# A change to a kernel

A Trainium2 kernel in raw Bass. Each change is traced through the code before it is run; then its result is given, and at the end why.

## The inputs

From the reference program:

~~~python
kernel_name = 'mk_xattn_ffn_d4_seqx_r8_6f6f52'
~~~

The reference program's inputs, by name, type and shape:

~~~text
x: float32 [4, 256, 256]
ctx_2048: float32 [4, 256, 256]
mask_BxSx4224_bf0: bool [4, 256, 528]
L0_xattn_Wq: float32 [256, 256]
L0_xattn_Wk: float32 [64, 256]
L0_xattn_Wv: float32 [64, 256]
L0_xattn_Wfc: float32 [256, 256]
L0_xattn_bfc: float32 [256]
L0_ffn_gate_w: float32 [256, 8]
L0_ffn_w1: float32 [8, 256, 128]
L0_ffn_b1: float32 [8, 128]
L0_ffn_w2: float32 [8, 128, 256]
L0_ffn_b2: float32 [8, 256]
L0_ffn_shared_w1: float32 [256, 256]
L0_ffn_shared_b1: float32 [256]
L0_ffn_shared_w2: float32 [256, 256]
L0_ffn_shared_b2: float32 [256]
L1_xattn_wq: float32 [256, 256]
L1_xattn_wk: float32 [256, 256]
L1_xattn_wv: float32 [256, 256]
L1_xattn_wo: float32 [256, 256]
L1_ffn_w1: float32 [1024, 256]
L1_ffn_w2: float32 [256, 1024]
L2_xattn_Wq: float32 [256, 256]
L2_xattn_Wk: float32 [256, 256]
L2_xattn_Wv: float32 [256, 256]
L2_ffn_W_fc: float32 [1024, 256]
L2_ffn_W_proj: float32 [256, 1024]
L3_xattn_Wq: float32 [256, 256]
L3_xattn_bq: float32 [256]
L3_xattn_Wkv: float32 [256, 512]
L3_xattn_bkv: float32 [512]
L3_xattn_Wp: float32 [256, 256]
L3_xattn_bp: float32 [256]
L3_ffn_router_w: float32 [256, 8]
L3_ffn_w1: float32 [8, 256, 1024]
L3_ffn_w2: float32 [8, 512, 256]
L3_ffn_w_gate: float32 [256, 1024]
L3_ffn_w_up: float32 [256, 1024]
L3_ffn_w_down: float32 [1024, 256]
~~~

## The kernel

This version passes the check below. Parts that the changes do not touch are left out, as marked.

~~~python
from contextlib import ExitStack
import numpy as np
import concourse.bass as bass
from concourse import mybir
F32 = mybir.dt.float32
BF16 = mybir.dt.bfloat16
I16 = mybir.dt.int16
U32 = mybir.dt.uint32
I32 = mybir.dt.int32
ACT = mybir.ActivationFunctionType
ALU = mybir.AluOpType
AX = mybir.AxisListType
P = 128
BATCH, SEQ, D = 4, 256, 256
TOK = BATCH * SEQ
NT = TOK // P
NC = D // P
HALF = TOK // 2
PARTS = 3
MAGIC = 1.5 * 2.0 ** 23
LN_EPS = 1e-5
class Core:
    def __init__(self, nc, ctx):
        self.nc, self.ctx, self.serial, self.used = nc, ctx, 0, []
# ... lines 25 to 32 left out
        self.identb = self.sb(ctx, "identb", [P, P], BF16)
        self.iota8 = self.sb(ctx, "iota8", [P, 8], F32)
        self.PS = ctx.enter_context(nc.psum_tensor("PS", [P, 8, 512], F32))
        self.out_stored = nc.alloc_semaphore("out_stored")
    def sb(self, ctx, name, shape, dt):
        self.serial += 1
        return ctx.enter_context(self.nc.sbuf_tensor(f"sb_{name}_{self.serial}", shape, dt))
# ... lines 40 to 69 left out
    def bank(self, b):
        return self.PS[:, b, :]
    def bank_bf16(self, b):
        return self.PS[:, b, :].bitcast(BF16)
# ... lines 74 to 80 left out
def setup(core, dram):
    nc = core.nc
    loaded, zeroed, made, iota_done = (core.sem(n) for n in ("loaded", "zeroed", "made", "iota_done"))
    with ExitStack() as ctx:
        iota_i = core.sb(ctx, "iota_i", [P, 8], I32)
        with nc.Block() as block:
# ... lines 87 to 98 left out
            def _(dve):
                dve.wait_ge(made, 1)
                dve.tensor_copy(core.identb[:, :], core.identf[:, :])
                dve.wait_ge(iota_done, 1)
                dve.tensor_copy(core.iota8[:, :], iota_i[:, :])
def project_tokens(pe, core, src, Wm, C, first_bank, tiles):
    for t in tiles:
        b, o = first_bank + t // 2, (t % 2) * D
        for c in range(NC):
            ins = pe.matmul(core.PS[:, b, o:o + C], src[:, c, t * P:(t + 1) * P], Wm[:, c, :],
                            start=(c == 0), stop=(c == NC - 1))
    return ins
def layer_norm(core, weights, ahead=None):
# ... lines 112 to 114 left out
    with ExitStack() as ctx:
# ... lines 116 to 121 left out
        def features(half, c):
            return core.XT[:, c, half * HALF:(half + 1) * HALF], core.bank(2 * half + c)
        with nc.Block() as block:
            @block.sync
            def _(sp):
                for dst, src in weights:
                    sp.dma_start(dst, src).then_inc(loaded, 16)
# ... lines 129 to 146 left out
            def _(act):
# ... lines 148 to 153 left out
                for half in range(2):
                    dst, src = features(half, 0)
                    act.wait_ge(transposed, 2 * half + 1)
                    act.activation(dst, src, ACT.Copy)
            @block.vector
            def _(dve):
# ... lines 160 to 174 left out
                for half in range(2):
                    dst, src = features(half, 1)
                    dve.wait_ge(transposed, 2 * half + 2)
                    dve.tensor_copy(dst, src)
def out_project(core, Wo, bias_dram):
# ... lines 180 to 182 left out
    with ExitStack() as ctx:
        BB = core.sb(ctx, "bias_all", [P, D], F32)
        with nc.Block() as block:
# ... lines 186 to 208 left out
            def _(act):
                for half in range(2):
                    act.wait_ge(transposed, 2 * half + 1)
                    act.activation(core.XT[:, 0, half * HALF:(half + 1) * HALF], core.bank(2 * half),
                                   ACT.Copy).then_inc(evacuated, 1)
            @block.vector
            def _(dve):
                for half in range(2):
                    dve.wait_ge(transposed, 2 * half + 2)
                    dve.tensor_copy(core.XT[:, 1, half * HALF:(half + 1) * HALF],
                                    core.bank(2 * half + 1)).then_inc(start, 1)
# ... lines 220 to 228 left out
def split_store(core, jobs):
    nc = core.nc
    units = []
    for i in range(PARTS):
        for n, (src, C, parts, store) in enumerate(jobs):
# ... lines 234 to 239 left out
    RING = 6
    stored = [core.sem(f"stored{i}") for i in range(RING)]
    with ExitStack() as ctx:
        PT, R = {}, {}
# ... lines 244 to 247 left out
        with nc.Block() as block:
            @block.scalar
            def _(act):
                for n in split_jobs:
                    act.activation(PT[n][:, 0], jobs[n][0], ACT.Copy).then_inc(high, 1)
                for k, n in enumerate(split_jobs):
                    act.wait_ge(rest, k + 1)
                    act.activation(PT[n][:, 1], R[n][:, :, :], ACT.Copy).then_inc(middle, 1)
                for u in range(0, len(units), 2):
# ... lines 257 to 260 left out
                    act.activation(TB[0:m, u % RING, :], core.bank_bf16(u % 8)[0:m, :],
                                   ACT.Copy).then_inc(ev_a, 1)
            @block.vector
            def _(dve):
# ... lines 265 to 270 left out
                for u in range(1, len(units), 2):
# ... lines 272 to 275 left out
                    dve.tensor_copy(TB[0:m, u % RING, :], core.bank_bf16(u % 8)[0:m, :]).then_inc(ev_v, 1)
            @block.tensor
            def _(pe):
                for u, (n, i, c, m, store) in enumerate(units):
                    if n in split_jobs:
                        k = split_jobs.index(n)
                        pe.wait_ge((high, middle, low)[i], k + 1)
                        src = PT[n][:, i]
                    else:
                        src = jobs[n][0]
                    if u >= 8:
                        pe.wait_ge((ev_a, ev_v)[u % 2], (u - 8) // 2 + 1)
                    for t in range(NT):
                        ins = pe.transpose(core.bank_bf16(u % 8)[0:m, t * P:(t + 1) * P],
                                           src[:, t, c * P:c * P + m], core.identb[:, :])
# ... lines 291 to 298 left out
def attention_l0(core, Wq, Wk, Wv, VE, q8, k8, ones_dram, scale, prefetch):
    nc = core.nc
    KD, GROUPS, PER, R8, RING, AHEAD = 64, 8, 4, 8, 4, 20
    PR = PARTS * R8
    RK, ROWS, LOW = 96, P, 64
    units = [("k", 0, KD, th) for th in range(2)] + [("q", c, P, th) for c in range(NC) for th in range(2)]
    NU = len(units)
# ... lines 306 to 308 left out
    ERING, MIX_LAG = 4, 2
# ... lines 310 to 327 left out
    names = ("projected", "v_projected", "high", "rest", "middle", "low", "stored_q0", "stored_q1",
             "padded", "cleared", "ones", "v_out", "k_ones", "prefetched", "max_scored", "maxed", "split", "max_turned", "max_out",
             "scored", "exped", "mixed", "summed", "turned", "inverted", "normed")
    (projected, v_projected, high, rest, middle, low, stored_q0, stored_q1,
     padded, cleared, ones, v_out, k_ones, prefetched, max_scored, maxed, split, max_turned, max_out,
     scored, exped, mixed, summed, turned, inverted, normed) = (core.sem(n) for n in names)
    q_in, k_in = ([core.sem(f"{n}{i}") for i in range(RING)] for n in ("q_in", "k_in"))
    stored_k = [core.sem(f"stored_k{i}") for i in range(PARTS)]
    m_in = [[core.sem(f"m_in{i}_{h}") for h in range(2)] for i in range(RING)]
    with ExitStack() as ctx:
# ... lines 338 to 340 left out
        Q = core.sb(ctx, "Q", [P, RING, PER * TOK], BF16)
        K = core.sb(ctx, "K", [P, RING, TOK], BF16)
# ... lines 343 to 346 left out
        E = core.sb(ctx, "E", [P, ERING, PER, SEQ], F32)
# ... lines 348 to 353 left out
        with nc.Block() as block:
            @block.sync
            def _(sp):
                def store_q(c, i, done, stored):
                    sp.wait_ge(done, 4 + 2 * c)
                    sp.dma_start(q8[32 * c:32 * c + 32, i], QP[:, c, i, :]).then_inc(stored, 16)
                def load_q(g, r):
                    sp.dma_start(Q[PR * r:PR * (r + 1), g % RING, :],
                                 q8[R8 * g:R8 * (g + 1)].rearrange("d i j t -> (d i) (j t)")
                                 ).then_inc(q_in[g % RING], 16)
                def load_k(g, r):
                    sp.dma_start(K[PR * r:PR * (r + 1), g % RING, :],
                                 k8[R8 * g:R8 * (g + 1), r].unsqueeze(1).to_broadcast([R8, PARTS, TOK])
                                 ).then_inc(k_in[g % RING], 16)
                def load(g):
                    if g >= RING:
                        sp.wait_ge(scored, STEPS * (g - RING + 1))
                    for r in range(PARTS):
                        load_k(g, r)
                        load_q(g, r)
                def load_max(n):
                    g, h = n // 2, n % 2
                    sp.wait_ge(max_out, n + 1)
                    for i in range(PARTS):
# ... lines 378 to 388 stand in the diff
                    load_k(0, i)
                sp.wait_ge(stored_q0, 16 * PARTS)
                for r in range(PARTS):
                    load_q(0, r)
                for i, done in enumerate((high, middle, low)):
                    store_q(1, i, done, stored_q1)
                load(1)
                load(2)
                load(3)
                sp.wait_ge(stored_q1, 16 * PARTS)
                for n in range(HALVES):
                    load_max(n)
                    g = n // 2
                    if n % 2 and g >= 1:
                        if g + RING - 1 < GROUPS:
                            load(g + RING - 1)
                        for dst, src in prefetch[g - 1::GROUPS - 1]:
                            sp.dma_start(dst, src).then_inc(prefetched, 16)
                sp.wait_ge(prefetched, 16 * len(prefetch))
            @block.tensor
            def _(pe):
                def wait_shared(event):
                    n = place_of[event]
                    if n >= 3:
                        kind, i = shared[n - 3]
                        pe.wait_ge({"max": maxed, "turn_max": max_out, "turn": normed}[kind], i + 1)
                def max_scores(m):
                    g, b, j = m // MAXES, m % MAXES // PER, m % PER
                    if m % MAXES == 0:
                        pe.wait_ge(q_in[g % RING], 16 * PARTS * (g // RING + 1))
                        pe.wait_ge(k_in[g % RING], 16 * PARTS * (g // RING + 1))
                    wait_shared(("max", m))
                    for i in range(2):
                        t = 2 * b + i
                        ins = pe.matmul(core.PS[:, shared_bank(("max", m)), i * SEQ:(i + 1) * SEQ],
                                        Q[0:RK, g % RING, j * TOK + t * P:j * TOK + (t + 1) * P],
                                        K[0:RK, g % RING, b * SEQ:(b + 1) * SEQ], start=True, stop=True)
                    ins.then_inc(max_scored, 1)
                def turn_max(n):
                    pe.wait_ge(split, n + 1)
                    wait_shared(("turn_max", n))
                    for t in range(NT // 2):
                        ins = pe.transpose(core.bank_bf16(shared_bank(("turn_max", n)))[0:PARTS * PER, t * P:(t + 1) * P],
                                           NP[:, n % 2, t].rearrange("p i j -> p (i j)"), core.identb[:, :])
                    ins.then_inc(max_turned, 1)
                def mix(s):
                    g, b, kt = steps[s]
                    pe.wait_ge(exped, s + 1)
                    if kt == 0 and s >= 2:
                        pe.wait_ge(summed, s // 2)
                    for j in range(PER):
                        ins = pe.matmul(core.PS[32 * j:32 * j + 32, 4, 0:SEQ], VE[:, 2 * b + kt, g, :],
                                        E[:, s % ERING, j, :], start=(kt == 0), stop=(kt == 1))
# ... lines 442 to 451 left out
                for u, (name, oc, m, th) in enumerate(units):
                    Wm, src = (Wk, core.CT) if name == "k" else (Wq, core.XT)
                    for c in range(NC):
                        ins = pe.matmul(core.PS[0:m, u, :], Wm[:, c, oc * P:oc * P + m],
                                        src[:, c, th * HALF:(th + 1) * HALF], start=(c == 0), stop=(c == NC - 1))
# ... lines 457 to 469 left out
                for s, (g, b, kt) in enumerate(steps):
                    if 2 * s + AHEAD < NM_ALL:
                        max_scores(2 * s + AHEAD)
                    if s == 0:
                        pe.wait_ge(k_ones, 16)
                    if s % 4 == 0:
                        pe.wait_ge(m_in[g % RING][s % STEPS // 4], 16 * PARTS * (g // RING + 1))
                    if s >= 2:
                        pe.wait_ge(exped, s - 1)
                    keys = slice(b * SEQ + kt * P, b * SEQ + (kt + 1) * P)
                    q = Q[0:ROWS, g % RING, :].rearrange("p (j t) -> p j t", t=TOK)
                    for n in range(2):
                        ins = pe.matmul(core.bank(2 * (s % 2) + n).rearrange("p (j q) -> p j q", q=SEQ),
                                        K[0:ROWS, g % RING, keys], q[:, 2 * n:2 * n + 2, b * SEQ:(b + 1) * SEQ],
# ... lines 484 to 499 left out
            def _(pool):
                pool.memset(K[LOW:P, :, :].bitcast(F32), 0.0).then_inc(padded, 1)
                for slot in range(RING):
                    pool.memset(Q[LOW:P, slot, :].bitcast(F32), 0.0).then_inc(padded, 1)
                pool.wait_ge(padded, 1 + RING)
                pool.memset(VE[:, :, :, :], 0.0).then_inc(cleared, 1)
                pool.wait_ge(cleared, 1)
# ... lines 507 to 520 left out
            def _(act):
                def copy_max(n):
# ... lines 523 to 526 left out
                    act.activation(MT[:, h, :], core.bank_bf16(shared_bank(("turn_max", n)))[0:PARTS * PER, 0:HALF],
                                   ACT.Copy).then_inc(max_out, 1)
                def take_sum(s):
# ... lines 530 to 533 left out
                    act.activation(OS[:, g % 2, b * SEQ:(b + 1) * SEQ], core.PS[:, 4, 0:SEQ],
                                   ACT.Copy).then_inc(summed, 1)
                for n in range(NU + 1):
                    if n < NU:
                        m = units[n][2]
                        act.wait_ge(projected, n + 1)
                        act.activation(part(n, 0), core.PS[0:m, n, :], ACT.Copy).then_inc(high, 1)
                    if n >= 1:
                        u, m = n - 1, units[n - 1][2]
                        act.wait_ge(rest, u + 1)
                        act.activation(part(u, 1), R[0:m, u, :], ACT.Copy).then_inc(middle, 1)
                copy_max(0)
                copy_max(1)
                for s in range(NS):
                    act.wait_ge(scored, s + 1)
                    if s >= ERING:
                        act.wait_ge(mixed, s - ERING + 1)
                    act.activation(E[:, s % ERING].rearrange("p j q -> p (j q)"),
                                   core.PS[:, 2 * (s % 2):2 * (s % 2) + 2, :].rearrange("p b n -> p (b n)"),
                                   ACT.Exp, scale=scale).then_inc(exped, 1)
# ... lines 554 to 559 left out
            def _(dve):
                def find_max(m):
                    g, b, j = m // MAXES, m % MAXES // PER, m % PER
                    dve.wait_ge(max_scored, m + 1)
                    dve.tensor_reduce(NM[:, g, 2 * b:2 * b + 2, j:j + 1],
                                      core.bank(shared_bank(("max", m))).rearrange("p (u k) -> p u k", k=SEQ),
                                      axis=AX.X, op=ALU.max, negate=True).then_inc(maxed, 1)
                def norm(n):
                    g, half = n // 2, n % 2
                    O = core.bank(shared_bank(("turn", n))).rearrange("p (t j n) -> p t j n", j=PER, n=32)
# ... lines 570 to 572 left out
                    dve.tensor_tensor(
                        core.XN[:, 4 * half:4 * half + 4, PER * R8 * g:PER * R8 * (g + 1)].rearrange(
                            "p t (j d) -> p t j d", d=R8),
                        O[:, :, :, 0:R8], RD[:, half].unsqueeze(3).to_broadcast([P, 4, PER, R8]),
                        ALU.mult).then_inc(normed, 1)
# ... lines 578 to 595 left out
def project_l2(core, Wq, Wv, QF, KF, VE, eps):
    nc = core.nc
    copied, q_projected, v_projected, cleared, ones, squared, meaned, rooted, inverted = (core.sem(n) for n in (
        "copied", "q_projected", "v_projected", "cleared", "ones", "squared", "meaned", "rooted", "inverted"))
# ... lines 600 to 603 left out
    with ExitStack() as ctx:
        SQ = [core.sb(ctx, f"rms_sq{i}", [P, NT, D], F32) for i in range(2)]
        MS = [core.sb(ctx, f"rms_ms{i}", [P, NT * 8, 4], F32) for i in range(2)]
        with nc.Block() as block:
# ... lines 608 to 613 left out
            def _(pool):
                pool.memset(VE[:, :, :, :], 0.0).then_inc(cleared, 1)
                pool.wait_ge(cleared, 1)
                pool.memset(VE[:, :, :, 8], 1.0).then_inc(ones, 1)
            @block.scalar
            def _(act):
                for i, T in enumerate((KF, QF)):
                    if i:
                        act.wait_ge(q_projected, 1)
                        act.activation(QF, tokens(0), ACT.Copy).then_inc(copied, 1)
# ... lines 624 to 629 left out
                act.activation(VE[:, :, :, 0:8], tokens(4).rearrange("p t (h d) -> p t h d", d=8), ACT.Copy)
            @block.vector
            def _(dve):
                chain = Chain(dve, core.sem("dve_chain"))
                dve.tensor_copy(KF, tokens(4)).then_inc(copied, 1)
                for i, T in enumerate((KF, QF)):
# ... lines 636 to 642 left out
                    dve.tensor_tensor(by_head(T), by_head(T), MS[i][:, :, :].unsqueeze(3).to_broadcast(
                        [P, NT * 8, 4, 8]), ALU.mult)
def stacked_loads(sp, tail, Q, K, g, ring, qs, ks, NK, q_in, k_in):
    R8, PER = 8, 4
    RK, ROWS = PARTS * PARTS * R8, 96
    n, slot = ROWS - RK, g % ring
    sp.dma_start(Q[0:RK, slot, :],
                 qs[g].unsqueeze(0).to_broadcast([PARTS, PARTS * R8, PER * TOK])).then_inc(q_in[slot], 16)
    for j in range(PARTS):
        sp.dma_start(K[j * PARTS * R8:(j + 1) * PARTS * R8, slot, :],
                     ks[g, j * R8:(j + 1) * R8, 0:NK * TOK].unsqueeze(0).to_broadcast([PARTS, R8, NK * TOK])
                     ).then_inc(k_in[slot], 16)
    if g < ring:
        sp.dma_start(Q[RK:ROWS, slot, :].rearrange("p (j t) -> p j t", t=TOK),
                     tail[n:2 * n].unsqueeze(1).to_broadcast([n, PER, TOK])).then_inc(q_in[slot], 16)
        sp.dma_start(K[RK:ROWS, slot, :].rearrange("p (j t) -> p j t", t=TOK),
                     tail[0:n].unsqueeze(1).to_broadcast([n, NK, TOK])).then_inc(k_in[slot], 16)
def attention_8(core, qs, ks, VE, tail, scale):
    nc = core.nc
    GROUPS, PER, R8 = 8, 4, 8
    ROWS, RING = 96, 3
    ERING, MIX_LAG = 4, 2
    with ExitStack() as ctx:
        Q = core.sb(ctx, "Q", [P, RING, PER * TOK], BF16)
        K = core.sb(ctx, "K", [P, RING, PER * TOK], BF16)
        E = core.sb(ctx, "E", [P, ERING, PER, SEQ], F32)
        OS = core.sb(ctx, "OS", [P, 2, TOK], F32)
        RD = core.sb(ctx, "RD", [P, 2, 4, PER], F32)
        q_in = [core.sem(f"q_in{i}") for i in range(RING)]
        k_in = [core.sem(f"k_in{i}") for i in range(RING)]
        scored, exped, mixed, summed, turned, inverted, normed = (core.sem(n) for n in (
            "scored", "exped", "mixed", "summed", "turned", "inverted", "normed"))
        units = [(g, b, kt) for g in range(GROUPS) for b in range(BATCH) for kt in range(2)]
        LAG = 4
        with nc.Block() as block:
            @block.sync
            def _(sp):
                for g in range(GROUPS):
                    if g >= RING:
                        sp.wait_ge(scored, 2 * BATCH * (g - RING + 1))
                    stacked_loads(sp, tail, Q, K, g, RING, qs, ks, PER, q_in, k_in)
            @block.tensor
            def _(pe):
                def mix(s):
                    g, b, kt = units[s]
                    pe.wait_ge(exped, s + 1)
                    if kt == 0 and s // 2 >= 2:
                        pe.wait_ge(summed, s // 2 - 1)
                    for j in range(PER):
                        ins = pe.matmul(core.PS[32 * j:32 * j + 32, 4 + s // 2 % 2, 0:SEQ],
                                        VE[:, 2 * b + kt, PER * g + j, :],
                                        E[:, s % ERING, j, :], start=(kt == 0), stop=(kt == 1))
                    ins.then_inc(mixed, 1)
                def turn(g):
                    pe.wait_ge(summed, BATCH * (g + 1))
                    if g:
                        pe.wait_ge(normed, 2 * g)
# ... lines 700 to 705 left out
                for s, (g, b, kt) in enumerate(units):
                    if b == 0 and kt == 0:
                        pe.wait_ge(q_in[g % RING], 16 * (g // RING + 1) + 16)
                        pe.wait_ge(k_in[g % RING], 16 * PARTS * (g // RING + 1) + 16)
                    if s >= 2:
                        pe.wait_ge(exped, s - 1)
                    keys = slice(b * SEQ + kt * P, b * SEQ + (kt + 1) * P)
                    q = Q[0:ROWS, g % RING, :].rearrange("p (j t) -> p j t", t=TOK)
                    k = K[0:ROWS, g % RING, :].rearrange("p (n t) -> p n t", t=TOK)
# ... lines 715 to 720 left out
                    if s >= 8 + LAG and (s - LAG) % 8 == 0:
                        turn((s - LAG) // 8 - 1)
# ... lines 723 to 726 left out
            def _(pool):
                for g in range(GROUPS):
                    for half in range(2):
                        piece = lambda T: T[:, 4 * half:4 * half + 4, PER * R8 * g:PER * R8 * (g + 1)]
                        pool.wait_ge(normed, 2 * g + half + 1)
                        pool.tensor_tensor(piece(core.X), piece(core.X), piece(core.XN), ALU.add)
            @block.scalar
            def _(act):
                for s in range(len(units)):
                    act.wait_ge(scored, s + 1)
                    if s >= ERING:
                        act.wait_ge(mixed, s - ERING + 1)
                    act.activation(E[:, s % ERING].rearrange("p j q -> p (j q)"),
                                   core.PS[:, 2 * (s % 2):2 * (s % 2) + 2, :].rearrange("p b n -> p (b n)"),
                                   ACT.Exp, scale=scale).then_inc(exped, 1)
            @block.vector
            def _(dve):
                def norm(g):
                    for half in range(2):
                        O = core.bank(6 + half).rearrange("p (t j n) -> p t j n", j=PER, n=32)
# ... lines 747 to 749 left out
                        dve.tensor_tensor(
                            core.XN[:, 4 * half:4 * half + 4, PER * R8 * g:PER * R8 * (g + 1)].rearrange(
                                "p t (j d) -> p t j d", d=R8),
                            O[:, :, :, 0:R8], RD[:, half].unsqueeze(3).to_broadcast([P, 4, PER, R8]),
                            ALU.mult).then_inc(normed, 1)
# ... lines 755 to 764 left out
def moe_gelu(core, ctx, W1, W2, B1, B2, GW):
# ... lines 766 to 771 left out
    NU = len(units)
# ... lines 773 to 781 left out
    with nc.Block() as block:
        @block.tensor
        def _(pe):
# ... lines 785 to 800 left out
            for u, (e, th) in enumerate(units):
                if u >= 4:
                    pe.wait_ge(acted, u - 3)
                for c in range(NC):
                    ins = pe.matmul(core.bank(u % 4), W1[:, c, e * P:(e + 1) * P],
# ... lines 806 to 821 left out
        def _(act):
            act.wait_ge(diff, 1)
            act.activation(EG[:, :], DF[:, :], ACT.Exp).then_inc(ex, 1)
            for u, (e, th) in enumerate(units):
# ... lines 826 to 828 left out
                act.activation(H[:, u % 2, :], core.bank(u % 4), ACT.Gelu, bias=B1[:, e:e + 1]).then_inc(acted, 1)
# ... lines 830 to 888 left out
    BEFORE = core.sb(ctx, "before", [P, P], F32)
# ... lines 890 to 974 left out
def moe_silu(core, ctx, W1, WGU, WD, GW, xs, ys, out):
# ... lines 976 to 982 left out
    NU = len(units)
# ... lines 984 to 993 left out
        core.sem(n) for n in ("scattered", "x_turned", "x_out", "up", "silued", "hidden", "h_turned", "h_out",
                              "down", "y_out", "merged"))
# ... lines 996 to 998 left out
    with nc.Block() as block:
# ... lines 1000 to 1091 left out
        def _(act):
            act_route(act)
            for n in range(NU + 1):
                if n < NU:
# ... lines 1096 to 1098 left out
                    act.activation(H[:, n % 2, :], core.bank(2 * (n % 2)), ACT.Silu).then_inc(silued, 1)
# ... lines 1100 to 1148 left out
def attention_l1(core, dram, Wq, Wk, Wv, Wo):
    nc = core.nc
    scale = 1.0 / np.sqrt(D).item()
    with ExitStack() as ctx:
# ... lines 1153 to 1159 left out
        ET = core.sb(ctx, "l1_ET", [P, 2, 4, P], F32)
# ... lines 1161 to 1165 left out
        with nc.Block() as block:
# ... lines 1167 to 1200 left out
            def _(act):
                for n, dst, src in copies():
                    if n % 2 == 0:
                        act.wait_ge(projected, n + 1)
                        act.activation(dst, src, ACT.Copy).then_inc(copied_a, 1)
            @block.vector
            def _(dve):
                for n, dst, src in copies():
                    if n % 2 == 1:
                        dve.wait_ge(projected, n + 1)
                        dve.tensor_copy(dst, src).then_inc(copied_v, 1)
        scored, maxed, biased, exped, inverted, normed, turned, turned_out, mixed, mixed_out, projected, added = (
            core.sem(n) for n in ("scored", "maxed", "biased", "exped", "inverted", "normed", "turned", "turned_out",
                                  "mixed", "mixed_out", "projected", "added"))
        with nc.Block() as block:
            @block.tensor
            def _(pe):
                def scores(t):
                    b = t // 2
                    if t >= 2:
                        pe.wait_ge(exped, t - 1)
# ... lines 1222 to 1227 left out
                def turn(t):
                    pe.wait_ge(normed, t + 1)
# ... lines 1230 to 1265 left out
            def _(act):
                for t in range(NT + 2):
                    if t < NT:
                        act.wait_ge(biased, t + 1)
                        if t >= 2:
                            act.wait_ge(normed, t - 1)
                        act.activation(E[:, t % 2, :], core.bank(t % 2), ACT.Exp, bias=NB[:, t:t + 1], scale=scale,
                                       accum_out=ZS[:, t:t + 1]).then_inc(exped, 1)
                    if 1 <= t < NT + 1:
# ... lines 1275 to 1278 left out
                        act.activation(ET[:, u % 2].rearrange("p k q -> p (k q)"), core.bank(2 + u % 2),
                                       ACT.Copy).then_inc(turned_out, 1)
            @block.vector
            def _(dve):
# ... lines 1283 to 1291 left out
                for t in range(NT + 3):
                    if t < NT:
                        dve.wait_ge(scored, t + 1)
                        dve.reduce_max(NM[:, t:t + 1], core.bank(t % 2), axis=AX.X).then_inc(maxed, 1)
                        dve.wait_ge(maxed, t + 1)
                        dve.tensor_scalar(NB[:, t:t + 1], NM[:, t:t + 1], -scale, None, ALU.mult).then_inc(biased, 1)
                        dve.wait_ge(exped, t + 1)
# ... lines 1299 to 1302 left out
                        dve.tensor_scalar(EN[:, t % 2, :], E[:, t % 2, :], RZ[:, t:t + 1], None,
                                          ALU.mult).then_inc(normed, 1)
# ... lines 1305 to 1308 left out
def ffn_ternary(core, W1, W2):
# ... lines 1310 to 1312 left out
    with ExitStack() as ctx:
# ... lines 1314 to 1346 left out
        with nc.Block() as block:
            @block.scalar
            def _(act):
# ... lines 1350 to 1361 left out
                for c in range(NC):
                    act.wait_ge(turned, c + 1)
                    act.activation(XQT[:, c, :], core.bank_bf16(1 + c), ACT.Copy)
            @block.tensor
            def _(pe):
# ... lines 1367 to 1370 left out
                for c in range(NC):
                    for t in range(NT):
                        ins = pe.transpose(core.bank_bf16(1 + c)[:, t * P:(t + 1) * P],
                                           XQ[:, t, c * P:(c + 1) * P], core.identb[:, :])
# ... lines 1375 to 1401 left out
        with nc.Block() as block:
            @block.tensor
            def _(pe):
                for t in range(NT):
                    if t >= 2:
                        pe.wait_ge(once, t - 1)
                    for n in range(2):
                        for c in range(NC):
                            ins = pe.matmul(core.bank(2 * (t % 2) + n), XQT[:, c, t * P:(t + 1) * P],
                                            T1[:, c, n * 512:(n + 1) * 512], start=(c == 0), stop=(c == NC - 1))
                    ins.then_inc(up, 1)
                for t in range(NT + 1):
                    if t < NT:
# ... lines 1415 to 1417 left out
                        for k in range(HC):
                            ins = pe.transpose(core.bank_bf16(4 + t % 2)[:, k * P:(k + 1) * P],
                                               HQ[:, t % 2, k * P:(k + 1) * P], core.identb[:, :])
# ... lines 1421 to 1433 left out
            def _(act):
# ... lines 1435 to 1451 left out
                for t in range(NT):
# ... lines 1453 to 1455 left out
                    act.activation(HQT[:, t % 2].rearrange("p k q -> p (k q)"), core.bank_bf16(4 + t % 2),
                                   ACT.Copy).then_inc(turned_out, 1)
# ... lines 1458 to 1489 left out
def ffn_relu2(core, W1, W2):
# ... lines 1491 to 1496 left out
    with ExitStack() as ctx:
# ... lines 1498 to 1500 left out
        with ExitStack() as prep:
# ... lines 1502 to 1508 left out
            with nc.Block() as block:
                @block.tensor
                def _(pe):
                    pe.wait_ge(blocked, 1)
                    for i in range(2):
                        pe.wait_ge(absd, i + 1)
                        for n in range(4):
                            ins = pe.matmul(core.bank(4 * i + n), BLK[:, :], WA[i][:, n * 512:(n + 1) * 512],
# ... lines 1517 to 1519 left out
                def _(act):
                    for i, Wm in enumerate((W1, W2)):
                        act.activation(WB[i][:, :], Wm.rearrange("p a b -> p (a b)"), ACT.Copy).then_inc(cast, 1)
                        act.wait_ge(cast, i + 1)
                        act.activation(WA[i][:, :], WB[i][:, :], ACT.Abs).then_inc(absd, 1)
                        if i == 0:
                            act.activation(XP[:, 0], core.XT[:, :, :], ACT.Copy).then_inc(x1, 1)
                    act.wait_ge(xrest, 1)
                    act.activation(XP[:, 1], REST[:, :, :], ACT.Copy).then_inc(x2, 1)
# ... lines 1529 to 1566 left out
        NU = len(units)
# ... lines 1568 to 1570 left out
        with nc.Block() as block:
            @block.tensor
            def _(pe):
                def go_up(n):
# ... lines 1575 to 1578 left out
                    for c in range(NC):
                        for i in range(PARTS):
                            ins = pe.matmul(core.bank(n % URING), Q1[:, c, k * P:(k + 1) * P],
# ... lines 1582 to 1621 left out
            def _(act):
                for n in range(NU + 2):
                    if n < NU:
# ... lines 1625 to 1627 left out
                        act.activation(R[:, n % 2, :], core.bank(n % URING), ACT.Relu).then_inc(relued, 1)
                    if 1 <= n <= NU:
# ... lines 1630 to 1632 left out
                        act.activation(HP[:, th, 0, k, :], H[:, u % R3, :], ACT.Copy).then_inc(p1, 1)
# ... lines 1634 to 1636 left out
                    if n >= 2:
# ... lines 1638 to 1640 left out
                        act.activation(HP[:, th, 1, k, :], DR[:, u % R3, :], ACT.Copy).then_inc(p2, 1)
# ... lines 1642 to 1676 left out
def quantise_l3(core, Wq, Wv, bq, bk, bv, QI, KF, VI, SQS, SV):
    nc = core.nc
    HEADS, HD = 16, 16
    QS = 1.0 / 127.0
    with ExitStack() as ctx:
# ... lines 1682 to 1691 left out
        bias_q = bq.unsqueeze(1).to_broadcast([P, NT, D])
        bias_k = bk.unsqueeze(1).to_broadcast([P, NT, D])
        projected, copied, k_copied, magic, q_inverse, q_ratio, v_out, v_inverse, vq, turned = (core.sem(n) for n in (
            "projected", "copied", "k_copied", "magic", "q_inverse", "q_ratio", "v_out", "v_inverse", "vq", "turned"))
        heads = lambda T: T.rearrange("p t (h d) -> p (t h) d", d=HD)
        with nc.Block() as block:
            @block.tensor
            def _(pe):
                project_tokens(pe, core, core.XT, Wq, D, 0, range(NT)).then_inc(projected, 1)
                pe.wait_ge(k_copied, 1)
                for oc in range(NC):
                    for th in range(2):
                        for c in range(NC):
                            ins = pe.matmul(core.bank(4 + 2 * oc + th), Wv[:, c, oc * P:(oc + 1) * P],
# ... lines 1706 to 1710 left out
                for c in range(NC):
                    for t in range(NT):
                        ins = pe.transpose(core.bank_bf16(t // 4)[:, (t % 4) * D + c * P:(t % 4) * D + (c + 1) * P],
                                           VQ[:, c, t * P:(t + 1) * P], core.identb[:, :])
                ins.then_inc(turned, 1)
            @block.gpsimd
            def _(pool):
# ... lines 1718 to 1720 left out
                pool.tensor_tensor(heads(TQ[:, :, :]), heads(QF[:, :, :]),
                                   IQ[:, :].unsqueeze(2).to_broadcast([P, NT * HEADS, HD]), ALU.mult
                                   ).then_inc(q_ratio, 1)
            @block.scalar
            def _(act):
# ... lines 1726 to 1738 left out
                act.activation(VI.rearrange("p t d -> p (t d)"), core.PS[:, 0:2, :].rearrange(
                    "p b n -> p (b n)").bitcast(BF16), ACT.Copy)
            @block.vector
            def _(dve):
# ... lines 1743 to 1748 left out
                chain(dve.tensor_scalar(SK[:, :], SK[:, :], QS, 1e-8, ALU.mult, ALU.max))
                chain(dve.reciprocal(IV[:, :], SK[:, :]))
                dve.wait_ge(projected, 1)
                dve.tensor_tensor(QF[:, :, :], psum_tokens(0), bias_q, ALU.add).then_inc(copied, 1)
                dve.wait_ge(copied, 1)
                chain(dve.tensor_reduce(SQS, heads(QF[:, :, :]), axis=AX.X, op=ALU.max, apply_absolute_value=True))
                chain(dve.tensor_scalar(SQS, SQS, QS, 1e-8 * HD ** 0.5, ALU.mult, ALU.max))
                dve.reciprocal(IQ[:, :], SQS).then_inc(q_inverse, 1)
                dve.wait_ge(q_inverse, 1)
                dve.tensor_scalar(SQS, SQS, HD ** -0.5, None, ALU.mult)
                chain(dve.tensor_tensor(heads(KB[:, :, :]), heads(KB[:, :, :]),
                                        IV[:, :].unsqueeze(2).to_broadcast([P, NT * HEADS, HD]), ALU.mult))
                chain(dve.tensor_scalar(KB[:, :, :], KB[:, :, :], MAGIC, -MAGIC, ALU.add, ALU.add))
                dve.wait_ge(v_out, NC)
                chain(dve.tensor_reduce(SV, VF[:, :, :], axis=AX.X, op=ALU.max, apply_absolute_value=True))
                chain(dve.tensor_scalar(SV, SV, QS, 1e-8, ALU.mult, ALU.max))
                dve.reciprocal(RV[:, :], SV).then_inc(v_inverse, 1)
                dve.wait_ge(q_ratio, 1)
                dve.tensor_scalar(QI, TQ[:, :, :], MAGIC, -MAGIC, ALU.add, ALU.add)
                dve.tensor_tensor(heads(KF), heads(KB[:, :, :]),
                                  SK[:, :].unsqueeze(2).to_broadcast([P, NT * HEADS, HD]), ALU.mult)
# ... lines 1770 to 1810 stand in the diff
                sp.wait_ge(prefetched, 16 * len(prefetch))
            @block.gpsimd
            def _(pool):
                pool.memset(K[:, :, :].bitcast(F32), 0.0).then_inc(cleared, 1)
                for n, (h, t) in enumerate(units):
                    pool.wait_ge(maxed, n + 1)
                    pool.tensor_scalar(NB[:, n:n + 1], NM[:, n:n + 1], scale_of(h, t), LN255,
# ... lines 1818 to 1861 stand in the diff
                        if n >= 3:
# ... lines 1863 to 1875 stand in the diff
                    u = n - 2
# ... lines 1877 to 1890 stand in the diff
    with ExitStack() as ctx:
        core = Core(nc, ctx)
        slot = [0]
        def place(specs):
            W = core.W[slot[0] % 2]
            slot[0] += 1
            at, views, loads = 0, {}, []
            for name, src in specs:
                if src.shape[0] % P == 0:
                    c, n = src.shape[0] // P, src.shape[1]
                    v = W[:, at:at + c * n].rearrange("p (c n) -> p c n", c=c)
                    loads.append((v, src.rearrange("(c p) n -> p c n", p=P)))
                    at += c * n
                else:
                    r, n = src.shape
                    v = W[0:r, at:at + n]
                    loads.append((v, src))
                    at += n
                views[name] = v
            assert at <= 5632, at
# ... lines 1911 to 1978 left out
        prefetch += [(scratch["xs"], dram["zero_row"].to_broadcast([scratch["xs"].shape[0], D]))]
        with ExitStack() as c4:
            VI = core.sb(c4, "L3VI", [P, NT, D], BF16)
            SQS = core.sb(c4, "L3SQS", [P, NT * 16], F32)
            SV = core.sb(c4, "L3SV", [P, NC], F32)
            with ExitStack() as c5:
# ... lines 1985 to 1987 left out
                quantise_l3(core, w["L3Wq"], w["L3Wv"], w["L3bq"][:, 0, :], w["L3bk"][:, 0, :], bvt,
                            QI[:, :, :], KF[:, :, :], VI[:, :, :], SQS[:, :], SV[:, :])
# ... lines 1990 to 1992 left out
            attention_l3(core, scratch["q16"], scratch["k16"], VI, SQS, prefetch)
# ... lines 1994 to 2052 left out
~~~

## The check

Each version is built for the chip and then run in the instruction-level simulator with its race detector on. The run must end, and the outputs must be finite and agree with the reference within bounds. A version can fail by a data race, a semaphore race, a deadlock, NaN or inf, wrong values, a read of memory that it has not written, or a refusal by the build. The simulator fills memory that was never written with NaN and refuses most reads of bytes that still belong to an earlier tile.

## Change 1, to the kernel above

~~~diff
--- before.py
+++ after.py
@@ -378,11 +378,11 @@
                         q = Q[RK + i:RK + i + 1, g % RING, :].rearrange("p (j t) -> p j t", t=TOK)
                         sp.dma_start(q[:, :, h * HALF:(h + 1) * HALF], MT[PER * i:PER * (i + 1), h, :]
                                      ).then_inc(m_in[g % RING][h], 16)
-                sp.wait_ge(padded, 1 + RING)
-                sp.dma_start(K[RK:RK + PARTS, :, :].rearrange("p r t -> p (r t)"), ones_dram).then_inc(k_ones, 16)
                 for i, done in enumerate((high, middle, low)):
                     sp.wait_ge(done, 2)
                     sp.dma_start(k8[:, i], KP[:, i, :]).then_inc(stored_k[i], 16)
+                sp.wait_ge(padded, 1 + RING)
+                sp.dma_start(K[RK:RK + PARTS, :, :].rearrange("p r t -> p (r t)"), ones_dram).then_inc(k_ones, 16)
                 for i, done in enumerate((high, middle, low)):
                     store_q(0, i, done, stored_q0)
                     sp.wait_ge(stored_k[i], 16)
@@ -1770,41 +1770,42 @@
 def attention_l3(core, qs, ks, VI, SQS, prefetch):
     nc = core.nc
     HEADS, HD = 16, 16
-    ROWS = 96
+    ROWS, WARM = 48, 12
     LN255 = float(np.log(255.0))
     KB = TOK // P
-    RING = 4
-    ERING, LAG = 3, 4
+    RING, SRING, ERING, TURN, LAG = 4, 3, 3, 3, 5
     units = [(h, t) for h in range(HEADS) for t in range(NT)]
     NU = len(units)
-    by_act = [u % 8 in (1, 3, 5, 7) for u in range(NU)]
+    by_act = [u % 3 == 1 for u in range(NU)]
     copied_before = lambda u, act: sum(1 for v in range(u) if by_act[v] == act)
     q_in = [core.sem(f"q_in{i}") for i in range(RING)]
     prefetched, cleared, scored, maxed, biased, exped, turned, out_a, out_v, mixed, inverted, normed = (core.sem(n) for n in (
         "prefetched", "cleared", "scored", "maxed", "biased", "exped", "turned", "out_a", "out_v", "mixed", "inverted", "normed"))
     with ExitStack() as ctx:
-        Q = core.sb(ctx, "l3_Q", [ROWS, RING, TOK], BF16)
-        K = core.sb(ctx, "l3_K", [ROWS, RING, TOK], BF16)
+        Q = core.sb(ctx, "l3_Q", [P, RING, TOK], BF16)
+        K = core.sb(ctx, "l3_K", [P, RING, TOK], BF16)
         E = core.sb(ctx, "l3_E", [P, 3, TOK], I16)
         ET = core.sb(ctx, "l3_ET", [P, ERING, KB, P], BF16)
         NM = core.sb(ctx, "l3_NM", [P, NU], F32)
         NB = core.sb(ctx, "l3_NB", [P, NU], F32)
         ZS = core.sb(ctx, "l3_ZS", [P, NU], F32)
         RZ = core.sb(ctx, "l3_RZ", [P, NU], F32)
-        S = lambda u: core.PS[:, 2 * (u % 2):2 * (u % 2) + 2, :].rearrange("p b n -> p (b n)")
+        S = lambda u: core.PS[:, 2 * (u % SRING):2 * (u % SRING) + 2, :].rearrange("p b n -> p (b n)")
         scale_of = lambda h, t: SQS[:, t * HEADS + h:t * HEADS + h + 1]
         def wait_turned_out(eng, u):
             eng.wait_ge(out_a if by_act[u] else out_v, copied_before(u + 1, by_act[u]))
         with nc.Block() as block:
             @block.sync
             def _(sp):
-                sp.wait_ge(cleared, 1)
                 for h in range(HEADS):
+                    if h == 0:
+                        sp.wait_ge(cleared, 2)
                     if h >= RING:
                         sp.wait_ge(scored, NT * (h - RING + 1))
-                    sp.dma_start(Q[:, h % RING, :], qs[h].unsqueeze(0).to_broadcast([ROWS // HD, HD, TOK])
+                    sp.dma_start(Q[0:ROWS, h % RING, :], qs[h].unsqueeze(1).to_broadcast([HD, PARTS, TOK])
                                  ).then_inc(q_in[h % RING], 16)
-                    sp.dma_start(K[0:PARTS * HD, h % RING, :], ks[h]).then_inc(q_in[h % RING], 16)
+                    sp.dma_start(K[0:ROWS, h % RING, :], ks[h].rearrange("(i d) t -> d i t", i=PARTS)
+                                 ).then_inc(q_in[h % RING], 16)
                     if h >= RING - 1:
                         for dst, src in prefetch[h - RING + 1::HEADS - RING + 1]:
                             sp.dma_start(dst, src).then_inc(prefetched, 16)
@@ -1818,44 +1819,54 @@
                                        ALU.mult, ALU.add).then_inc(biased, 1)
             @block.tensor
             def _(pe):
+                def keep_warm(b):
+                    pe.matmul(core.bank(b), core.identb[:, :], VI[:, 0:2, :].rearrange("p t d -> p (t d)"),
+                              start=True, stop=True)
+                for i in range(WARM):
+                    keep_warm(7)
                 for n in range(NU + LAG):
                     if n < NU:
                         h, t = units[n]
                         if t == 0:
                             pe.wait_ge(q_in[h % RING], 32 * (h // RING + 1))
-                        if n >= 2:
-                            pe.wait_ge(exped, n - 1)
+                        if n >= SRING:
+                            pe.wait_ge(exped, n - SRING + 1)
+                        keep_warm(2 * (n % SRING))
                         for half in range(2):
-                            ins = pe.matmul(core.bank(2 * (n % 2) + half), Q[:, h % RING, t * P:(t + 1) * P],
+                            ins = pe.matmul(core.bank(2 * (n % SRING) + half), Q[:, h % RING, t * P:(t + 1) * P],
                                             K[:, h % RING, half * HALF:(half + 1) * HALF], start=True, stop=True)
                         ins.then_inc(scored, 1)
-                    if 2 <= n < NU + 2:
-                        u = n - 2
+                    if TURN <= n < NU + TURN:
+                        u = n - TURN
                         pe.wait_ge(exped, u + 1)
-                        if u >= 2:
-                            wait_turned_out(pe, u - 2)
+                        if u >= 1:
+                            wait_turned_out(pe, u - 1)
                         for k in range(KB):
-                            ins = pe.transpose(core.bank_bf16(4 + u % 2)[:, k * P:(k + 1) * P],
+                            ins = pe.transpose(core.bank_bf16(6)[:, k * P:(k + 1) * P],
                                                E[:, u % 3, k * P:(k + 1) * P].bitcast(BF16), core.identb[:, :])
                         ins.then_inc(turned, 1)
                     if n >= LAG:
                         u = n - LAG
                         h, t = units[u]
                         wait_turned_out(pe, u)
-                        if t == 0 and h >= 2:
-                            pe.wait_ge(normed, h - 1)
+                        if t == 0 and h >= 1:
+                            pe.wait_ge(normed, h)
                         for k in range(KB):
-                            ins = pe.matmul(core.PS[:, 6 + h % 2, t * HD:(t + 1) * HD], ET[:, u % ERING, k, :],
+                            ins = pe.matmul(core.PS[:, 7, t * HD:(t + 1) * HD], ET[:, u % ERING, k, :],
                                             VI[:, k, h * HD:(h + 1) * HD], start=(k == 0), stop=(k == KB - 1))
                         ins.then_inc(mixed, 1)
             def copy_out(eng, u):
                 eng.wait_ge(turned, u + 1)
                 if u >= ERING:
                     eng.wait_ge(mixed, u - ERING + 1)
-                return ET[:, u % ERING].rearrange("p k q -> p (k q)"), core.PS[:, 4 + u % 2, :].bitcast(I16)
+                return ET[:, u % ERING].rearrange("p k q -> p (k q)"), core.PS[:, 6, :].bitcast(I16)
             @block.scalar
             def _(act):
                 for n in range(NU + 3):
+                    u = n - 2
+                    if 0 <= u < NU and by_act[u]:
+                        dst, src = copy_out(act, u)
+                        act.activation(dst, src, ACT.Copy).then_inc(out_a, 1)
                     if n < NU:
                         h, t = units[n]
                         act.wait_ge(biased, n + 1)
@@ -1863,13 +1874,10 @@
                             act.wait_ge(turned, n - 2)
                         act.activation(E[:, n % 3, :], S(n), ACT.Exp, bias=NB[:, n:n + 1], scale=scale_of(h, t),
                                        accum_out=ZS[:, n:n + 1]).then_inc(exped, 1)
-                    u = n - 2
-                    if 0 <= u < NU and by_act[u]:
-                        dst, src = copy_out(act, u)
-                        act.activation(dst, src, ACT.Copy).then_inc(out_a, 1)
             @block.vector
             def _(dve):
-                for n in range(NU + LAG + 2):
+                dve.memset(Q[:, :, :].bitcast(F32), 0.0).then_inc(cleared, 1)
+                for n in range(NU + LAG + 1):
                     if n < NU:
                         dve.wait_ge(scored, n + 1)
                         dve.tensor_reduce(NM[:, n:n + 1], S(n), axis=AX.X, op=ALU.max, negate=True).then_inc(maxed, 1)
@@ -1877,14 +1885,14 @@
                     if 0 <= u < NU and not by_act[u]:
                         dst, src = copy_out(dve, u)
                         dve.tensor_copy(dst, src).then_inc(out_v, 1)
-                    u = n - LAG - 2
+                    u = n - LAG - 1
                     if u >= 0 and u % NT == NT - 1:
                         h = u // NT
                         dve.wait_ge(mixed, u + 1)
                         dve.reciprocal(RZ[:, h * NT:(h + 1) * NT], ZS[:, h * NT:(h + 1) * NT]).then_inc(inverted, 1)
                         dve.wait_ge(inverted, h + 1)
                         dve.tensor_tensor(core.XN[:, :, h * HD:(h + 1) * HD],
-                                          core.PS[:, 6 + h % 2, 0:NT * HD].rearrange("p (t d) -> p t d", d=HD),
+                                          core.PS[:, 7, 0:NT * HD].rearrange("p (t d) -> p t d", d=HD),
                                           RZ[:, h * NT:(h + 1) * NT].unsqueeze(2).to_broadcast([P, NT, HD]),
                                           ALU.mult).then_inc(normed, 1)
 def layers_kernel(nc, dram, scratch, out):
~~~

### Trace

**Step 1, the hunks in order.**
- Hunk 1 (`attention_l0`, sync queue): the `padded` wait and the `ones_dram` DMA into `K[RK:RK+PARTS]` (`k_ones`) move behind the three `k8` stores.
- Hunk 2 (`attention_l3` head): `ROWS` 48, `WARM` 12, `SRING` 3, `TURN` 3, `LAG` 5. `by_act` becomes `u % 3 == 1`. Q and K get P partitions, S uses banks 0-5. `cleared` is awaited at 2, and Q and K rows 0-47 are loaded in (d i) order.
- Hunk 3 (PE and ACT): `keep_warm` matmuls on bank 7 and on each score bank, turns in bank 6 alone, mixes in bank 7 alone with `normed` awaited at h. ACT copies before its exp.
- Hunk 4 (ACT and DVE): the old ACT copy goes. DVE zeroes Q and its loop ends at `NU + LAG + 1`.
- Hunk 5 (DVE): the norm runs at `u = n - LAG - 1` and reads bank 7.

**Step 2, hunk 1.** Could `load_k` now precede the zeroing of K rows 64-127? `load_k(0, i)` comes in the loop after `sp.wait_ge(padded, 1 + RING)`, so it does not. Could the stores wait on something that needs `k_ones`? They wait on `high`, `middle` and `low` at 2, which come from the projection copies. The PE asks for `k_ones` only at `s == 0` of the score loop, after the projections. The ones rows are 72-74 and `load_k` fills 0-71, so those writes are disjoint.

**Step 3, Q and K in `attention_l3`.** `cleared` gets 1 from `pool.memset(K...)` and 1 from `dve.memset(Q...)`. The wait for 2 can only be met by both, so every load follows both memsets. Rows 48-127 are then zero in Q and in K, and a contraction over 128 rows adds 0. Row 3d+i of Q holds q[d]. Row 3d+i of K holds part i of k[d], since `ks[h]` has 48 rows ordered (i d). The sum over d and i is the old product. The per-partition size of Q and K is 4 × 1024 × 2 = 8192 bytes as before, because fewer partitions still reserve the bytes on all 128.

Slot reuse: at h=4 sync waits for `scored` 8 × 1, which covers every read of slot 0 by head 0. `q_in` at 32 × (h//4 + 1) matches two DMAs of 16 on the slot, and the next pair is issued only after the previous use was scored.

**Step 4, score banks.** At n=3 the PE waits `exped` 1 and then writes banks 0-1, first by `keep_warm(0)`. Exp 0 waits for `biased` 1, which waits for `maxed` 1, so both readers of banks 0-1 are finished. At n=20 the banks are 4-5 and `exped` 18 covers unit 17, which used 4-5. `keep_warm` is followed on the same queue by a `start=True` matmul over the whole bank, so its data is replaced; the Trainium skill's PSUM page has matmul writes landing in issue order. Its operands are `identb` and `VI`, both bf16, with 512 output columns, one bank. `quantise_l3` writes VI before this call.

**Step 5, bank 6 and ET.** The turn of u waits for the copy of u-1 through `wait_turned_out(pe, u - 1)`. For u=2, `by_act[1]` is true and `out_a` is awaited at 1, the one ACT copy among units 0 and 1. Bank 6 is therefore free before each overwrite. ET slot u%3 is reused only after `mixed` u-2, that is, after mix u-3.

**Step 6, bank 7.** Writing head h at t=0 waits for `normed` h, so heads 0 to h-1 have been read. No overwrite is unordered. What remains is whether that `normed` can always arrive, since bank 7 is now single and the old code asked only for h-1.

**Step 7, iterations by hand before the first head change.** PE iteration n runs scores n, turn n-3, mix n-5. DVE iteration n runs max n, then the copy of `u = n - 2` if it is not ACT's (that line stands printed just ahead of the last hunk), then the norm if n-6 ends a head. ACT iteration n runs the copy of n-2 if its own, then exp n.

At n=4 DVE copies unit 2 (2%3=2): it needs `turned` 3, which comes from PE iteration 5. PE iteration 5 needs scores 5 with `exped` 3, turn 2 with `exped` 3 and the copy of unit 1, then mix 0. ACT made copy 1 in its iteration 3, before exp 3. All arrive, so a copier waits one PE iteration ahead of its own number. That is harmless while PE can move on.

**Step 8, iteration 13.** On the PE at n=13:
- scores 13 wait `exped` 11, and `scored` becomes 14;
- the turn of u=10 waits `exped` 11 and the copy of 9, and `turned` becomes 11;
- the mix of u=8 is h=1, t=0: it waits for the copy of 8, then `pe.wait_ge(normed, h)` with h=1.

The first increment of `normed` is DVE's norm of head 0, at `u = n - LAG - 1 = 7`, so at DVE n=13. In that iteration DVE first reduces scores 13, which are available. It then takes u=11: 11 % 3 = 2, so `by_act[11]` is false and `copy_out(dve, 11)` issues `eng.wait_ge(turned, 12)`.

`turned` 12 comes from the turn of unit 11, which the PE issues at n = 11 + TURN = 14. The PE stands at n=13 on `normed` 1. DVE stands on `turned` 12 with the norm behind that wait.

**Step 9, does any other path break the circle?** Only the PE increments `turned`, and both queues are in program order: the PE cannot reach iteration 14 past its semaphore wait, and DVE cannot reach the norm past its own. ACT could help only if unit 11 were its copy, which `u % 3 == 1` excludes. `turned` stands at exactly 11, units 0 to 10. So the circle closes on every schedule. The old code had turn lag 2 and asked only for `normed` h-1 with h >= 2, so it had slack of a whole head.

**Step 10, remaining places.** The DVE loop ends at n=133 with u=127, so the last norm would be issued. The ACT order, copy then exp, asks `turned` n-1 from PE iteration n+1, which needs only `exped` n-1 and closes. The norm has one PSUM input and the copies are plain.

**Step 11, weighing.** No unordered access, illegal operand or wrong value appears up to iteration 13. The circle between `normed` 1 and `turned` 12 is certain and comes at the first head change, before any output is written. The forecast is a hang.

Verdict before the run: it deadlocks (chance of passing: 3 in 100).

### Result

The version deadlocked.

~~~text
DeadlockException: Deadlock detected!
simulate(): machine quiescent with 39 timeline(s) still parked — deadlock:
  core 0 I-10747: parked on SemWait { wait: SyncWait { sync_type: semaphore, id: 217, ant_name: Some("biased_457"), wait_mode: sem_ge_imm, wait_value: Some(15), wait_reg: None }, receive_overhead_ns: 4 }
  core 0 I-11256: parked on SemWait { wait: SyncWait { sync_type: semaphore, id: 219, ant_name: Some("turned_459"), wait_mode: sem_ge_imm, wait_value: Some(12), wait_reg: None }, receive_overhead_ns: 11 }
  core 0 I-7404: parked on SemWait { wait: SyncWait { sync_type: semaphore, id: 215, ant_name: Some("scored_455"), wait_mode: sem_ge_imm, wait_value: Some(16), wait_reg: None }, receive_overhead_ns: 0 }
  core 0 I-7482: parked on SemWait { wait: SyncWait { sync_type: semaphore, id: 216, ant_name: Some("maxed_456"), wait_mode: sem_ge_imm, wait_value: Some(15), wait_reg: None }, receive_overhead_ns: 35 }
[cut]
~~~

## Trying a fix

Step 8 already found it. The message's `turned` 12 is DVE's copy wait for unit 11; `biased` 15, `maxed` 15 and `scored` 16 are ACT, Pool and sync starved behind it. `normed` 1 must precede that copy, so the norm moves ahead; lags and banks stay.

~~~diff
--- before.py
+++ after.py
@@ -1882,8 +1882,4 @@
                         dve.wait_ge(scored, n + 1)
                         dve.tensor_reduce(NM[:, n:n + 1], S(n), axis=AX.X, op=ALU.max, negate=True).then_inc(maxed, 1)
-                    u = n - 2
-                    if 0 <= u < NU and not by_act[u]:
-                        dst, src = copy_out(dve, u)
-                        dve.tensor_copy(dst, src).then_inc(out_v, 1)
                     u = n - LAG - 1
                     if u >= 0 and u % NT == NT - 1:
@@ -1896,4 +1892,8 @@
                                           RZ[:, h * NT:(h + 1) * NT].unsqueeze(2).to_broadcast([P, NT, HD]),
                                           ALU.mult).then_inc(normed, 1)
+                    u = n - 2
+                    if 0 <= u < NU and not by_act[u]:
+                        dst, src = copy_out(dve, u)
+                        dve.tensor_copy(dst, src).then_inc(out_v, 1)
 def layers_kernel(nc, dram, scratch, out):
     with ExitStack() as ctx:
~~~

At DVE n=8h+13 the norm needs `mixed` 8h+8 from PE iteration 8h+12. The preceding DVE copy, at most unit 8h+10, needs the turn that PE iteration 8h+13 issues before its `normed` wait, and the max needs only that iteration's scores. The circle therefore opens at every head. All waits and both bank guards remain. The remaining risk is a fault behind the hang, such as the new Q and K layout or `keep_warm`. Chance of passing: 88 in 100.

The patched version passed the check.

The pass confirms that moving the norm ahead of the copy cures the deadlock, and that nothing behind it fails the check; it does not prove each hunk alone, and the patched version was not run on a chip. The patch adds no wait. Where DVE copies unit 8h+11, that copy now follows the norm of head h, and the turn it needs is one that the PE issues only after that norm's release.

## Why change 1 failed

The rule comes from the code: an in-order queue must not put a release behind a wait for work that its partner issues only once released. Two mix banks, with a wait only for the head before the last, kept the old kernel clear of it. The Trainium skill's page on debugging hangs names unsatisfiable semaphore waits as a cause, so a chip would hang too (not run).

The trace in hindsight. The forecast of a hang was right, and by the true cause: steps 8 and 9 hold.

Step 1 is false where it puts `keep_warm` matmuls "on each score bank": `keep_warm(2 * (n % SRING))` writes only banks 0, 2 and 4, the first of each pair.

Step 2 is false where it says "The ones rows are 72-74". The printed `RK, ROWS, LOW = 96, P, 64` makes `K[RK:RK + PARTS]` rows 96-98; they are still disjoint from rows 0-71.

Step 10 is false where it says "needs only `exped` n-1". The turn of n-2 in PE iteration n+1 also waits for the copy of n-3, and the PE must first pass iteration n's mix, with its copy wait and, at a head start, its `normed` wait.

The patched version leaves the other changes as they were and passes, so none of them fails this check in that version.

To carry over. When a double-buffered PSUM bank becomes single and lags change, run the first reuse by hand: check that the consumer's release is not queued behind a wait for work that the producer issues only after that release.
